# A change to a kernel

A Trainium2 kernel in raw Bass. Each change is traced through the code before it is run; then its result is given, and at the end why.

## The inputs

The reference program's inputs, by name, type and shape:

~~~text
x: float32 [8, 2048, 128]
adj: float32 [2048, 2048]
L0_gnn_Theta1: float32 [640, 128]
L0_gnn_bias: float32 [128]
L1_gnn_w: float32 [128, 128]
L1_gnn_a_src: float32 [128]
L1_gnn_a_dst: float32 [128]
~~~

## The kernel

This version passes the check below. Parts that the changes do not touch are left out, as marked.

~~~python
import concourse.bass as bass
from concourse import mybir
from contextlib import ExitStack
F32 = mybir.dt.float32
F32R = mybir.dt.float32r
BF16 = mybir.dt.bfloat16
I32 = mybir.dt.int32
ALU = mybir.AluOpType
ACT = mybir.ActivationFunctionType
AX = mybir.AxisListType
RMAX = bass.bass_isa.ReduceOp.max
P = 128
B, N, D = 8, 2048, 128
HB = B // 2
W = HB * D
NT = N // P
Q = 4
KQ = NT // Q
EPS = 1e-5
SLOPE = 0.2
NW = 4
NG = NT // NW
PER = 3
NB = -(-NT // PER)
GC = D + 1
GE = D + 2
GB = HB - 1
SPAN = 64.0
FAR = 1e30
DMA = 16
def wait_alone(eng, sem, value, passed):
    eng.wait_ge(sem, value)
    eng.sem_inc(passed, 1)
def wait(eng, sem, value):
    if not isinstance(value, int) or value > 0:
        eng.wait_ge(sem, value)
TILES = 8
CHUNKS = 2 * TILES
MT = 4
PRODUCTS = 14
LAST = PRODUCTS * CHUNKS
RAW = ((0, 0), (0, 1), (0, 0), (1, 1), (1, 1), (1, 0), (0, 1), (0, 0), (0, 1), None, None, (1, 1), None, None)
SUMS = {2: 0, 3: 1, 5: 2, 6: 3}
STORED = {9: 0, 10: 1, 12: 2, 13: 3}
SECOND_RAW = {2: (1, 0), 5: (1, 1)}
SECOND_SUM = {3: 0, 6: 1}
MASKS = {0: 0, 1: 1, 4: 2, 10: 3}
MASK_BLOCK = ((0, 0), (0, 1), (1, 1), (1, 0))
APART = 10
HOMES = (dict(Z11=2, Z21=1, Z12=5, Z22=4, R12=0, R11=3, R22=2, R21=1),
         dict(Z11=3, Z21=1, Z12=0, Z22=2, R12=5, R11=4, R22=3, R21=1))
ADDS = (0, 1, 1, 2, 1, 2, 1)
CLOSING = (1, 4, 5, 6)
JOBS = 2 * NT
def job_place(j):
    if j < NT:
        return 0, j
    return 1, (j - NT) // 2 + TILES * ((j - NT) % 2)
def project_slot(j):
    return j - 2
def done_slot(n, m):
    return n * CHUNKS + TILES * (m // MT + 1)
def closing_place(i):
    m = i % TILES
    return ((0, m), (0, TILES + m), (1, TILES + m), (1, m))[i // TILES % 4]
def closing_slot(i):
    group, m = divmod(i, TILES)
    return done_slot(7 * (group // 4) + CLOSING[group % 4], m) + m % MT
def closing_index(n, m):
    return (4 * (n // 7) + CLOSING.index(n % 7)) * TILES + m
def c_slot(v):
    return closing_slot(JOBS + v) + v % MT
def parts_slot(n, k):
    if n == 0:
        return k - 1
    return (n - 1) * CHUNKS + TILES + k + 1
def x_slot(v):
    return c_slot(v) - 1
def turn_slot(n, k):
    return NT + 2 * k + 1 if n == 2 else (n - 1) * CHUNKS + k + 2
def bank_turn(n, m):
    return n * TILES + m
def acc_bank(n, m):
    if n < 2:
        return m % MT
    if n < 7:
        return (bank_turn(n, m) + MT) % 8
    return bank_turn(n, m) % 5
def acc_before(n, m):
    bank = acc_bank(n, m)
    for turn in range(bank_turn(n, m) - 1, -1, -1):
        if acc_bank(*divmod(turn, TILES)) == bank:
            return divmod(turn, TILES)
    return None
def added_count(n, m):
    pair, p = divmod(n, 7)
    return TILES * (sum(ADDS) * pair + sum(ADDS[:p])) + ADDS[p] * (m + 1)
def layers(nc, wide, x, adj, theta, bias, gw, a_src, a_dst, z_dram, s_dram, mt_dram, x1_dram, g_dram, ds_dram, pad_dram, out):
    ctx = ExitStack()
    with ctx:
        def sb(name, shape, dt=F32):
            return ctx.enter_context(nc.sbuf_tensor(name, shape, dt))
        def sem(name):
            return ctx.enter_context(nc.semaphore(name))
        with nc.sbuf_tensor("blocks", [P, 6, TILES, W], F32) as blocks:
# ... lines 106 to 110 left out
        with nc.sbuf_tensor("parts", [P, TILES, 2, W], F32R) as parts:
# ... lines 112 to 122 left out
        with nc.sbuf_tensor("mask", [P, Q, KQ * P], BF16) as mask, nc.sbuf_tensor("mask_t", [P, Q, KQ * P], BF16) as mask_t:
# ... lines 124 to 128 left out
        ident = sb("ident", [P, P])
# ... lines 130 to 134 left out
        sd = sb("sd", [P, 4, HB])
        rstd = sb("rstd", [P, 4, HB])
        nmr = sb("nmr", [P, 4, HB])
        eps_t = sb("eps_t", [P, 1])
        eps_root = sb("eps_root", [P, 1])
        dm = sb("dm", [P, 2, 7])
        span = sb("span", [P, 2])
        rq = sb("rq", [P, 2, 2, NT])
        rden = sb("rden", [P, NT])
        ps = ctx.enter_context(nc.psum_tensor("ps", [P, 8, 512], F32))
        PS_T, PS_Z2, PS_Z1, PS_Z0 = 4, 5, 6, 7
        PS_TC, PS_G = 5, (6, 7)
        second = xt[:, :, :, :].rearrange("p s b f -> p s (b f)")
        s_b = [s_b0[:, :], a_raw[:, :, :].rearrange("p q c -> p (q c)")]
        x1 = [x1_t[:, e] for e in range(2)]
        g = [g0[:, :, :], g1[:, :, :]]
        z_flat = z_st[:, :, :, :].rearrange("p e a w -> p (e a w)")
        g_st = [g_st0[:, :, :], z_flat[:, 0:HB * GE].rearrange("p (b c) -> p b c", b=HB)]
        pad = t_cat[0:DMA, 0, :]
        th = z_flat[:, 0:5 * D].rearrange("p (m d) -> p m d", m=5)
        w_t = g_st0[:, 0, 0:D]
        a_cols = g_st0[:, 0, D:D + 2]
# ... lines 157 to 169 left out
        ht_ready = sem("ht_ready")
# ... lines 171 to 175 left out
        g_staged = sem("g_staged")
# ... lines 177 to 187 left out
        chunk_used = sem("chunk_used")
# ... lines 189 to 198 left out
        mask_ready = sem("mask_ready")
        mask_turned = [sem(f"mask_turned{q}") for q in range(Q)]
        mask_out = [sem(f"mask_out{q}") for q in range(Q)]
        mt_in = [sem(f"mt_in{k}") for k in range(NG)]
        g_in = [sem(f"g_in{e}") for e in range(2)]
        s_in = [sem(f"s_in{e}") for e in range(2)]
        x1_in = [sem(f"x1_in{e}") for e in range(2)]
        own_max = sem("own_max")
        all_max = sem("all_max")
        passed = sem("passed")
        guard = sem("guard")
        r_done = sem("r_done")
        factors = sem("factors")
        span_done = sem("span_done")
        clipped = sem("clipped")
        t_ready = sem("t_ready")
        g_scaled = sem("g_scaled")
        w_ready = sem("w_ready")
        w_used = sem("w_used")
# ... lines 218 to 231 left out
        def adjacency(block, r):
            i, j = block
            return adj_v[TILES * j + r % TILES, :, 2 * i + r // TILES, :]
        def home(n, name):
            return blocks[:, HOMES[n // 7][name]]
        def factor_tile(n, k):
            name = ("Z11", "Z21", "Z12", "Z12", "Z21", "Z12", "Z22")[n % 7]
            return home(n, name)[:, k, :]
        def acc(n, m):
            return ps[:, acc_bank(n, m), :]
        def await_tile(eng, n, m):
            if m % MT < MT - 1:
                eng.wait_ge(tile_done, (2 * n + m // MT) * (MT - 1) + m % MT + 1)
            else:
                eng.wait_ge(chunk_used, done_slot(n, m))
        def c_bank(v):
            return PS_TC if c_slot(v) + 5 < LAST - 1 else PS_G[0]
        def mask_place(c):
            n, r = divmod(c, CHUNKS)
            i, j = MASK_BLOCK[MASKS[n]]
            return TILES * i + MT * (r // TILES), (TILES * j + r % TILES) * P
        def mask_count(c):
            n, r = divmod(c, CHUNKS)
            return MASKS[n] * CHUNKS + r + 1
        def sum_count(c):
            n, r = divmod(c, CHUNKS)
            return SUMS[n] * CHUNKS + r + 1
        def slot_uses(order, c):
            return order * (CHUNKS // Q) + c % CHUNKS // Q + 1
        block = ctx.enter_context(nc.Block())
        @block.sync
        def _(sp):
            def load_x(j):
                s = j % 4
                if j >= 4:
                    sp.wait_ge(h_ready, j - 3)
                if j < JOBS:
                    half, t = job_place(j)
                else:
                    half, t = closing_place(j)
                    if j < JOBS + 4:
                        sp.wait_ge(sum_ready, len(SUMS) * CHUNKS)
                    else:
                        sp.wait_ge(x1_out[s], (j - JOBS) // 4 * DMA)
                    if j == JOBS + TILES:
                        sp.wait_ge(mask_ready, len(MASKS) * CHUNKS)
                sp.dma_start(xt[:, s], x_v[half, t]).then_inc(x_in[s], DMA)
# ... lines 279 to 309 left out
            def store_sum(c):
                n, r = divmod(c, CHUNKS)
                sp.wait_ge(sum_ready, sum_count(c))
                sp.dma_start(s_dram[SUMS[n], r], a_raw[:, c % Q, :]).then_inc(sum_out[c % Q], DMA)
            def turn_mask(c):
                q = c % Q
                uses = slot_uses(MASKS[c // CHUNKS], c)
                sp.wait_ge(mask_ready, mask_count(c))
                if uses > 1:
                    sp.wait_ge(mask_out[q], (uses - 1) * DMA)
                sp.dma_start_transpose(mask_t[:, q, :].rearrange("c (k p) -> c k p", k=KQ),
                                       mask[:, q, :]).then_inc(mask_turned[q], DMA)
            def store_mask(c):
                q = c % Q
                w, column = mask_place(c)
                sp.wait_ge(mask_turned[q], slot_uses(MASKS[c // CHUNKS], c) * DMA)
                sp.dma_start(mt_dram[w:w + MT, :, column:column + P].rearrange("w c p -> c w p"),
                             mask_t[:, q, :].rearrange("c (w p) -> c w p", w=MT)).then_inc(mask_out[q], DMA)
            def load_z(i):
                half, t = closing_place(i)
                hop, s = i // JOBS, i % 2
                j = t if half == 0 else NT + 2 * (t % TILES) + t // TILES
                sp.wait_ge(z_out[hop][j % 2], (j // 2 + 1) * DMA)
                if i >= 2:
                    sp.wait_ge(closed, i - 1)
                sp.dma_start(zin[:, s, :], z_dram[half, hop, t]).then_inc(z_in[s], DMA)
# ... lines 336 to 349 left out
            def load_gs(half, k, e):
                sp.dma_start(g[e], g_v[half, k]).then_inc(g_in[e], DMA)
                sp.dma_start(s_b[e], s_v[half, k].partition_broadcast(P)).then_inc(s_in[e], DMA)
            def load(half, k, e, seq):
                sp.wait_ge(batch_out, (half * HB + k) + 1)
                load_gs(half, k, e)
                sp.wait_ge(stored[e], seq * DMA + DMA)
                sp.dma_start(x1[e], x1_v[half, k]).then_inc(x1_in[e], DMA)
            for j in range(4):
                load_x(j)
                if j == 0:
                    sp.dma_start(th[:, :, :], theta.rearrange("(m f) o -> f m o", f=D)).then_inc(theta_in, DMA)
                    sp.dma_start(bias_b[:, :], bias.partition_broadcast(P)).then_inc(theta_in, DMA)
            for c in range(Q):
                load_chunk(c)
            sp.dma_start(w_ext[:, 0:D], gw).then_inc(w_in, DMA)
            sp.dma_start(a_cols[:, 0:1], a_dst.rearrange("(f a) -> f a", a=1)).then_inc(w_in, DMA)
            sp.dma_start(a_cols[:, 1:2], a_src.rearrange("(f a) -> f a", a=1)).then_inc(w_in, DMA)
            for c in range(3, LAST + 13):
                if 0 <= c - 3 < LAST and (c - 3) // CHUNKS in SUMS:
# ... lines 370 to 395 left out
                if c == 230:
                    sp.wait_ge(split_ready, LAST)
                    load_gs(0, 1, 1)
            for x1_stored in x1_out:
# ... lines 400 to 416 left out
        def _(pool):
            nc.gpsimd.memset(ident[:, :], 0.0).then_inc(ident_ready, 1)
            pool.wait_ge(ident_ready, 1)
            nc.gpsimd.affine_select(out=ident[:, :], in_=ident[:, :], compare_op=ALU.not_equal, fill=1.0,
                                    base=0, pattern=[[-1, P]], channel_multiplier=1).then_inc(ident_ready, 1)
            def make_mask(c):
                n, q = c // CHUNKS, c % Q
                uses = slot_uses(MASKS[n], c)
                if n == APART:
                    pool.wait_ge(second_in[q], slot_uses(len(SUMS), c) * DMA)
                    a = second[:, q, :]
                else:
                    pool.wait_ge(a_in[q], (c // Q + 1) * DMA)
                    a = a_raw[:, q, :]
                if uses > 1:
                    pool.wait_ge(mask_turned[q], (uses - 1) * DMA)
                nc.gpsimd.tensor_scalar(mask[:, q, :], a, 0.0, None, ALU.is_gt).then_inc(mask_ready, 1)
            def make_sum(c):
                n, q = c // CHUNKS, c % Q
                pool.wait_ge(a_in[q], (c // Q + 1) * DMA)
                pool.wait_ge(second_in[q], slot_uses(SUMS[n], c) * DMA)
                nc.gpsimd.tensor_tensor(a_raw[:, q, :], a_raw[:, q, :], second[:, q, :],
                                        ALU.add if n == 5 else ALU.subtract).then_inc(sum_ready, 1)
            def close(i):
                group, m = divmod(i, TILES)
                n, s = 7 * (group // 4) + CLOSING[group % 4], i % 2
                tile = home(n, ("R11", "R21", "R22", "R12")[group % 4])[:, m, :]
                pool.wait_ge(added, added_count(n, m))
                pool.wait_ge(z_in[s], (i // 2 + 1) * DMA)
                nc.gpsimd.tensor_tensor(tile, tile, zin[:, s, :], ALU.add).then_inc(closed, 1)
            def store_z(j):
                half, t = job_place(j)
                e = j % 2
                pool.wait_ge(z1_staged, j + 1)
                pool.dma_start(z_dram[half, 0, t], z_st[:, e, 0, :]).then_inc(z_out[0][e], DMA)
                pool.wait_ge(z0_staged, j + 1)
                pool.dma_start(z_dram[half, 1, t], z_st[:, e, 1, :]).then_inc(z_out[1][e], DMA)
            def store_x1(v):
                half, t = closing_place(v)
                s = v % 4
                pool.wait_ge(x1_ready, v + 1)
                pool.dma_start(x1_dram[half, t], xt[:, s].rearrange("p b f -> p (b f)")).then_inc(x1_out[s], DMA)
            def store_c(v):
                half, t = closing_place(v)
                e = v % 2
                pool.wait_ge(g_staged, v + 1)
                if v == NT:
                    pool.wait_ge(ds_turned, 1)
                nc.gpsimd.tensor_copy(ds_keep[:, :, :, t].rearrange("p k b -> p b k"), g_st[e][:, :, D:GE]).then_inc(ds_kept, 1)
                pool.dma_start(g_dram[half, t], g_st[e].rearrange("p b c -> p (b c)")).then_inc(g_out[e], DMA)
            def store_ds(half):
                pool.wait_ge(ds_staged, half + 1)
                pool.dma_start(ds_dram[half], ds_row[:, :]).then_inc(ds_out, DMA)
            def reduce_max(b, e):
                wait_alone(pool, own_max, b * 2 + 2, passed)
                nc.gpsimd.partition_all_reduce(dm[:, e, 2:4], dm[:, e, 0:2], P, RMAX).then_inc(all_max, 1)
            def store(b, e):
                pool.wait_ge(batch_out, b + 3)
                pool.dma_start(out_v[b], x1[e]).then_inc(stored[e], DMA)
            for s in range(-5, LAST + NT):
# ... lines 477 to 490 left out
                        store_c(v)
                if s == 200:
                    pool.wait_ge(projected, JOBS)
                    nc.gpsimd.memset(pad, 0.0).then_inc(pad_ready, 1)
                    pool.wait_ge(pad_ready, 1)
                    for e in range(2):
                        pool.dma_start(pad_dram[e], pad).then_inc(stored[e], DMA)
                if s == 210:
                    store_ds(0)
                if s == 213:
                    reduce_max(0, 0)
                if s == 231:
                    reduce_max(1, 1)
            store_ds(1)
            with pool.Fori(0, B // 2 - 1) as i:
                for e in range(2):
                    store(i * 2 + e, e)
                    reduce_max(i * 2 + (e + 2), e)
            store(B - 2, 0)
            for e in range(2):
                pool.wait_ge(stored[e], (B // 2 - e) * DMA + DMA)
        @block.scalar
        def _(act):
            def high(c):
                n, q = c // CHUNKS, c % Q
                if n in SUMS:
                    act.wait_ge(sum_ready, sum_count(c))
                else:
                    act.wait_ge(a_in[q], (c // Q + 1) * DMA)
                if c >= Q:
                    act.wait_ge(chunk_used, c - Q + 1)
                nc.scalar.activation(a_hi[:, q].rearrange("p k c -> p (k c)"), a_raw[:, q, :],
                                     ACT.Copy).then_inc(hi_ready, 1)
            def copy_product(n, m):
                await_tile(act, n, m)
                nc.scalar.activation(home(n, "R12")[:, m, :], acc(n, m), ACT.Copy).then_inc(copied, 1)
            def deviation(j):
                s = j % 4
                act.wait_ge(var_ready, j + 1)
                nc.scalar.activation(sd[:, s, :], mv[:, s, :, 1], ACT.Sqrt, bias=eps_t[:, :]).then_inc(sd_ready, 1)
            def normalise(j):
                s = j % 4
                act.wait_ge(norm_ready, j + 1)
                if j >= 2:
                    act.wait_ge(transposed, j - 1)
                for b in range(HB):
                    done = nc.scalar.activation(h[:, j % 2, D * b:D * (b + 1)], xt[:, s, b, :], ACT.Relu,
                                                bias=nmr[:, s, b:b + 1], scale=rstd[:, s, b:b + 1])
                done.then_inc(h_ready, 1)
            def copy_ht(j, bank):
                act.wait_ge(transposed, j + 1)
                if j >= 2:
                    act.wait_ge(projected, j - 1)
                nc.scalar.activation(ht[:, j % 2, :], ps[:, bank, :], ACT.Copy).then_inc(ht_ready, 1)
            def keep_z2(j):
                half, t = job_place(j)
                tile = home(0, ("Z11", "Z21", "Z12", "Z22")[2 * half + t // TILES])[:, t % TILES, :]
                act.wait_ge(projected, j + 1)
                nc.scalar.activation(tile, ps[:, PS_Z2, :], ACT.Copy).then_inc(z2_ready, 1)
            def stage_z1(j):
                e = j % 2
                act.wait_ge(projected, j + 1)
                if j >= 2:
                    act.wait_ge(z_out[0][e], j // 2 * DMA)
                nc.scalar.activation(z_st[:, e, 0, :], ps[:, PS_Z1, :], ACT.Copy).then_inc(z1_staged, 1)
            def high_part(n, k):
                if n < 2:
                    act.wait_ge(z2_ready, TILES * n + k + 1)
                elif n == 6:
                    act.wait_ge(z2_ready, JOBS)
                elif n == 7:
                    act.wait_ge(closed, closing_index(1, k) + 1)
                elif n == 8:
                    act.wait_ge(closed, closing_index(4, k) + 1)
                elif n == 13:
                    act.wait_ge(closed, closing_index(5, k) + 1)
                else:
                    act.wait_ge(turned, (n // 7 * 4 + n % 7 - 2) * TILES + k + 1)
                if n >= 1:
                    act.wait_ge(chunk_used, (n - 1) * CHUNKS + TILES + k + 1)
                nc.scalar.activation(parts[:, k, 0, :], factor_tile(n, k), ACT.Copy).then_inc(part_hi, 1)
            def stage_g(v):
                e = v % 2
                act.wait_ge(projected, JOBS + v + 1)
                if v >= 2:
                    act.wait_ge(ds_kept, v - 1)
                    act.wait_ge(g_out[e], v // 2 * DMA)
                if v == 1:
                    for z_stored in z_out[0] + z_out[1]:
                        act.wait_ge(z_stored, JOBS // 2 * DMA)
                nc.scalar.activation(g_st[e][:, 0:GB, :].rearrange("p b c -> p (b c)"), ps[:, PS_G[0], 0:GB * GE], ACT.Copy)
                nc.scalar.activation(g_st[e][:, GB, :], ps[:, PS_G[1], 0:GE], ACT.Copy).then_inc(g_staged, 1)
            def stage_ds(half, bank):
                act.wait_ge(ds_turned, half + 1)
                if half:
                    act.wait_ge(ds_out, DMA)
                nc.scalar.activation(ds_row[:, :], ps[:, bank, 0:P], ACT.Copy).then_inc(ds_staged, 1)
            def factor(i, e):
                b = i * 2 + e
                act.wait_ge(guard, b * 3 + 3)
                nc.scalar.activation(rq[:, e, 0, :], g[e][:, :, D], ACT.Exp, bias=dm[:, e, 5:6], scale=1 - SLOPE).then_inc(r_done, 1)
                nc.scalar.activation(rq[:, e, 1, :], g[e][:, :, D], ACT.Exp, bias=dm[:, e, 6:7], scale=SLOPE).then_inc(r_done, 1)
                act.wait_ge(r_done, b * 2 + 2)
                nc.scalar.activation(g[e][:, :, D], g[e][:, :, D], ACT.Exp, bias=dm[:, e, 6:7],
                                     scale=SLOPE).then_inc(factors, 1)
                act.wait_ge(clipped, b + 1)
                nc.scalar.activation(s_b[e], s_b[e], ACT.Exp, bias=dm[:, e, 5:6],
                                     scale=SLOPE - 1).then_inc(t_ready, 1)
            act.sem_inc(bank_free, NB + 1)
            act.wait_ge(set_up, 1)
            nc.scalar.activation(eps_root[:, :], eps_t[:, :], ACT.Sqrt)
            for s in range(-7, LAST + NT):
                if 0 <= s + 3 < LAST:
                    high(s + 3)
                for n in (0, 7):
                    for m in range(TILES):
                        if done_slot(n, m) == s:
                            copy_product(n, m)
                for j in range(JOBS):
                    if project_slot(j) == s:
                        copy_ht(j, PS_T)
                for j in range(JOBS):
                    if project_slot(j) == s - 1:
                        keep_z2(j)
                        stage_z1(j)
                for k in range(TILES):
                    if parts_slot(0, k) == s:
                        high_part(0, k)
                for j in range(JOBS):
                    if project_slot(j) == s + 2:
                        normalise(j)
                for j in range(JOBS):
                    if project_slot(j) == s + 3:
                        deviation(j)
                for v in range(JOBS):
                    if c_slot(v) == s - 6:
                        copy_ht(JOBS + v, c_bank(v))
                for v in range(JOBS):
                    if c_slot(v) == s - 3:
                        deviation(JOBS + v)
                for n in range(1, PRODUCTS):
                    for k in range(TILES):
                        if parts_slot(n, k) == s:
                            high_part(n, k)
                for v in range(JOBS):
                    if c_slot(v) == s - 7:
                        stage_g(v)
                for v in range(JOBS):
                    if c_slot(v) == s - 4:
                        normalise(JOBS + v)
                if s == 209:
                    stage_ds(0, PS_TC)
                if s == 219:
                    factor(0, 0)
                if s == 234:
                    factor(0, 1)
            stage_ds(1, PS_G[1])
            def divide(i, e):
                b = i * 2 + e
                act.wait_ge(batch_out, b + 2)
                for k in range(NB):
                    act.wait_ge(inv_done, b * NB + (k + 1))
                    for t in range(k * PER, min(NT, (k + 1) * PER)):
                        col = GC * (t - k * PER)
                        last = nc.scalar.activation(scaled[:, t, :], ps[:, k, col:col + D], ACT.Copy, scale=rden[:, t:t + 1])
                    last.then_inc(bank_free, 1)
# ... lines 657 to 667 left out
        def _(dve):
            def low(c):
                q = c % Q
                dve.wait_ge(hi_ready, c + 1)
                nc.vector.tensor_tensor(a_lo[:, q].rearrange("p k c -> p (k c)"), a_raw[:, q, :],
                                        a_hi[:, q].rearrange("p k c -> p (k c)").bitcast(F32),
                                        ALU.subtract).then_inc(split_ready, 1)
            def low_part(n, k):
                dve.wait_ge(part_hi, TILES * n + k + 1)
                nc.vector.tensor_tensor(parts[:, k, 1, :], factor_tile(n, k), parts[:, k, 0, :].bitcast(F32),
                                        ALU.subtract).then_inc(part_ready, 1)
# ... lines 679 to 718 left out
            def stats(j):
                s = j % 4
                for b in range(HB):
                    last = nc.vector.bn_stats(bst[:, s, b, :], xt[:, s, b, :])
                last.then_inc(bn_done, 1)
                dve.wait_ge(bn_done, j + 1)
                for b in range(HB):
                    last = nc.vector.bn_aggr(mv[:, s, b, :], bst[:, s, b, :])
                last.then_inc(var_ready, 1)
            def stats_a(j):
                dve.wait_ge(x_in[j % 4], (j // 4 + 1) * DMA)
                stats(j)
            def norms(j):
                s = j % 4
                dve.wait_ge(sd_ready, j + 1)
                nc.vector.reciprocal(rstd[:, s, :], sd[:, s, :]).then_inc(rstd_done, 1)
                dve.wait_ge(rstd_done, j + 1)
                nc.vector.scalar_tensor_tensor(nmr[:, s, :], mv[:, s, :, 0], -1.0, rstd[:, s, :],
                                               ALU.mult, ALU.mult).then_inc(norm_ready, 1)
            def stage_z0(j):
                e = j % 2
                dve.wait_ge(projected, j + 1)
                if j >= 2:
                    dve.wait_ge(z_out[1][e], j // 2 * DMA)
                z0 = ps[:, PS_Z0, :].rearrange("p (b f) -> p b f", b=HB)
                nc.vector.tensor_tensor(z_st[:, e, 1, :].rearrange("p (b f) -> p b f", b=HB), z0,
                                        bias_b[:, :].unsqueeze(1).broadcast_to([P, HB, D]), ALU.add).then_inc(z0_staged, 1)
            def residual(v):
                j = JOBS + v
                s = j % 4
                group, m = divmod(j, TILES)
                n = 7 + CLOSING[group % 4]
                tile = home(n, ("R11", "R21", "R22", "R12")[group % 4])[:, m, :]
                dve.wait_ge(closed, j + 1)
                dve.wait_ge(x_in[s], (j // 4 + 1) * DMA)
                xs = xt[:, s].rearrange("p b f -> p (b f)")
                nc.vector.scalar_tensor_tensor(xs, tile, 0.0, xs, ALU.max, ALU.add).then_inc(x1_ready, 1)
                dve.wait_ge(x1_ready, v + 1)
                stats(j)
            def own(i, e):
                dve.wait_ge(g_in[e], i * DMA + DMA)
                nc.vector.reduce_max(dm[:, e, 0:1], g[e][:, :, D], AX.X).then_inc(own_max, 1)
                nc.vector.tensor_reduce(dm[:, e, 1:2], g[e][:, :, D], AX.X, ALU.min, negate=True).then_inc(own_max, 1)
            def clip(i, e):
                b = i * 2 + e
                dve.wait_ge(all_max, b + 1)
                for slot, by in ((4, -1.0), (5, SLOPE - 1), (6, -SLOPE)):
                    nc.vector.tensor_scalar(dm[:, e, slot:slot + 1], dm[:, e, 2:3], by, None, ALU.mult).then_inc(guard, 1)
                nc.vector.tensor_tensor(span[:, 0:1], dm[:, e, 2:3], dm[:, e, 3:4], ALU.add).then_inc(span_done, 1)
                dve.wait_ge(span_done, b * 2 + 2)
                nc.vector.tensor_tensor(span[:, 1:2], span[:, 1:2], span[:, 0:1], ALU.max).then_inc(span_done, 1)
                dve.wait_ge(s_in[e], i * DMA + DMA)
                dve.wait_ge(guard, b * 3 + 3)
                nc.vector.tensor_scalar(s_b[e], s_b[e], dm[:, e, 4:5], None, ALU.max).then_inc(clipped, 1)
            def scale(i, e):
                dve.wait_ge(factors, i * 2 + (e + 1))
                nc.vector.tensor_tensor(g[e][:, :, 0:D], g[e][:, :, 0:D],
                                        rq[:, e, 1, :].unsqueeze(2).broadcast_to([P, NT, D]),
                                        ALU.mult).then_inc(g_scaled, 1)
            def weights(i, e, jj, slots):
                b = i * 2 + e
                dve.wait_ge(t_ready, b + 1)
                dve.wait_ge(mt_in[jj], NW * DMA)
                for u in slots:
                    dve.wait_ge(w_used, b * NT + jj * NW + (u + 1))
                    nc.vector.scalar_tensor_tensor(wt[:, u, :], s_b[e], rq[:, e, 0, bass.ds(jj * NW + u, 1)],
                                                   mt[:, jj * NW + u, :], ALU.max, ALU.mult).then_inc(w_ready, 1)
            def finish(i, e, last):
                b = i * 2 + e
                dve.wait_ge(x1_in[e], i * DMA + DMA)
                def add(k):
                    dve.wait_ge(bank_free, b * NB + (NB + k + 2))
                    tiles = slice(k * PER, min(NT, (k + 1) * PER))
                    nc.vector.tensor_tensor(x1[e][:, tiles], scaled[:, tiles, :], x1[e][:, tiles], ALU.add).then_inc(part_out, 1)
                for k in range(NB):
# ... lines 794 to 796 left out
                    else:
                        dve.wait_ge(w_used, b * NT + (NT + NW))
                    nc.vector.reciprocal(rden[:, first:first + n],
                                         ps[:, k, 0:n * GC].rearrange("p (n c) -> p n c", n=n)[:, :, D]).then_inc(inv_done, 1)
                    if last and k >= 2:
                        add(k - 2)
# ... lines 803 to 817 left out
                if not last:
                    scale(*nxt)
                    weights(*nxt, 0, range(NW - 1))
                finish(i, e, last)
                if not last:
                    weights(*nxt, 0, range(NW - 1, NW))
            dve.sem_inc(batch_out, 2)
            nc.vector.memset(span[:, 1:2], 0.0).then_inc(span_done, 1)
            nc.vector.memset(eps_t[:, :], EPS).then_inc(set_up, 1)
            for s in range(-7, LAST + NT):
                for n in range(PRODUCTS):
                    for m in range(TILES):
                        if n % 7 and done_slot(n, m) == s:
                            add_product(n, m)
                for j in range(JOBS):
                    if project_slot(j) == s + 2:
                        norms(j)
                for v in range(JOBS):
                    if c_slot(v) == s - 4:
# ... lines 837 to 853 left out
                if s == -4:
# ... lines 855 to 858 left out
                    nc.vector.tensor_tensor(t_cat[:, 2, :], th[:, 0, :], t_cat[:, 0, :], ALU.subtract).then_inc(set_up, 1)
                    dve.wait_ge(set_up, 4)
                    nc.vector.tensor_scalar(t_cat[:, 0, :], t_cat[:, 0, :], 2.0, None, ALU.mult).then_inc(set_up, 1)
                if s == 30:
                    dve.wait_ge(w_done, 1)
                    nc.vector.tensor_copy(w_t, ps[:, PS_T, 0:D]).then_inc(set_up, 1)
                if s == 31:
                    dve.wait_ge(w_done, 2)
                    nc.vector.tensor_copy(w_ext[:, D:D + 2], ps[:, PS_Z2, 0:2]).then_inc(set_up, 1)
                if s == 213:
                    own(0, 0)
                if s == 218:
                    clip(0, 0)
                if s == 220:
                    scale(0, 0)
                if 221 <= s < 221 + NW:
                    u = s - 221
                    dve.wait_ge(chunk_used, LAST - TILES + 2 * u + 2)
                    weights(0, 0, 0, range(u, u + 1))
                elif 221 + NW <= s < 221 + NT:
                    jj, u = divmod(s - 221, NW)
                    weights(0, 0, jj, range(u, u + 1))
                if s == 229:
                    own(0, 1)
                if s == 233:
                    clip(0, 1)
                if s == 236:
                    scale(0, 1)
                if s >= 221 + NT:
                    u = s - 221 - NT
                    weights(0, 1, 0, range(u, u + 1))
                for v in range(JOBS):
                    if c_slot(v) == s - 2:
                        residual(v)
            finish(0, 0, False)
            weights(0, 1, 0, range(NW - 1, NW))
            batch(0, 1)
            with dve.Fori(1, B // 2 - 1) as i:
                for e in range(2):
# ... lines 898 to 903 left out
        def _(pe):
            def transposes(j, bank):
                pe.wait_ge(h_ready, j + 1)
                if j > 0:
                    pe.wait_ge(ht_ready, j)
                if bank == PS_G[0]:
                    pe.wait_ge(g_staged, j - JOBS)
                for b in range(HB):
                    last = nc.tensor.transpose(ps[:, bank, D * b:D * (b + 1)], h[:, j % 2, D * b:D * (b + 1)], ident[:, :])
                last.then_inc(transposed, 1)
            def project_a(j):
                pe.wait_ge(ht_ready, j + 1)
                if j > 0:
                    pe.wait_ge(z2_ready, j)
                    pe.wait_ge(z1_staged, j)
                    pe.wait_ge(z0_staged, j)
                for b in range(HB):
                    h_t = ht[:, j % 2, D * b:D * (b + 1)]
                    for m, bank in enumerate((PS_Z2, PS_Z1, PS_Z0)):
                        last = nc.tensor.matmul(ps[:, bank, D * b:D * (b + 1)], h_t, t_cat[:, m, :], start=True, stop=True)
                last.then_inc(projected, 1)
            def project_c(v):
                j = JOBS + v
                pe.wait_ge(ht_ready, j + 1)
                if v >= 1:
                    pe.wait_ge(g_staged, v)
                for b in range(HB):
                    col = GE * (b % GB)
                    last = nc.tensor.matmul(ps[:, PS_G[b // GB], col:col + GE], ht[:, j % 2, D * b:D * (b + 1)], w_ext[:, :],
                                            start=True, stop=True)
                last.then_inc(projected, 1)
            def turn_ds(half, bank):
                pe.wait_ge(ds_kept, (half + 1) * NT)
                if half:
                    pe.wait_ge(g_staged, JOBS)
                else:
                    pe.wait_ge(ht_ready, JOBS + 18)
                nc.tensor.transpose(ps[:, bank, 0:P], ds_keep[:, :, :, :].rearrange("p k b t -> p (k b t)"),
                                    ident[:, :]).then_inc(ds_turned, 1)
            def open_bank(n, m):
                before = acc_before(n, m)
# ... lines 945 to 957 left out
            def chunk(c):
# ... lines 959 to 965 left out
                for mm in range(MT):
# ... lines 967 to 972 left out
                    if k == TILES - 1 and mm < MT - 1:
                        last.then_inc(tile_done, 1)
                last.then_inc(chunk_used, 1)
            def group(b, e, jj, first=False, final=False, slots=range(NW)):
                for u in slots:
                    pe.wait_ge(w_ready, b * NT + jj * NW + (u + 1))
                    for t in range(NT):
                        opens = first and u == 0 and t % PER == 0
                        if opens:
                            pe.wait_ge(bank_free, b * NB + (t // PER + 2))
                        col = GC * (t % PER)
                        last = nc.tensor.matmul(ps[:, t // PER, col:col + GC], wt[:, u, P * t:P * (t + 1)],
                                                g[e][:, jj * NW + u, 0:GC], start=opens, stop=True, skip_group_check=True)
                        if final and u == NW - 1 and t % PER == PER - 1:
                            last.then_inc(bank_done, 1)
                    last.then_inc(w_used, 1)
            pe.sem_inc(w_used, NW)
            pe.wait_ge(ident_ready, 2)
            for s in range(-3, LAST + NT):
# ... lines 992 to 1005 left out
                        transposes(j, PS_T)
                for j in range(JOBS):
                    if project_slot(j) == s:
                        project_a(j)
                for v in range(JOBS):
                    if c_slot(v) == s - 6:
                        project_c(v)
                if s == 209:
                    pe.wait_ge(ds_staged, 1)
                for v in range(JOBS):
                    if c_slot(v) == s - 5:
                        transposes(JOBS + v, c_bank(v))
                if s == 29:
                    pe.wait_ge(w_in, 3 * DMA)
                    pe.wait_ge(ht_ready, JOBS)
                    nc.tensor.transpose(ps[:, PS_T, 0:D], w_ext[:, 0:D], ident[:, :]).then_inc(w_done, 1)
                if s == 30:
                    pe.wait_ge(set_up, 6)
                    pe.wait_ge(z2_ready, JOBS)
                    nc.tensor.matmul(ps[:, PS_Z2, 0:2], w_t, a_cols, start=True, stop=True).then_inc(w_done, 1)
                if s == 208:
                    turn_ds(0, PS_TC)
            def rest(b, e):
                with pe.Fori(1, NG - 1) as jj:
                    group(b, e, jj)
                group(b, e, NG - 1, final=True)
            def batch(b, e):
                pe.wait_ge(g_scaled, b + 1)
                group(b, e, 0, first=True)
                rest(b, e)
            with pe.Fori(0, B // 2 - 1) as i:
                for e in range(2):
                    batch(i * 2 + (e + 1), 1 - e)
            batch(B - 1, 1)
def layer1_wide(nc, wide, adj, x1_dram, g_dram, ds_dram, out):
    ctx = ExitStack()
    with ctx:
        def sb(name, shape, dt=F32):
            return ctx.enter_context(nc.sbuf_tensor(name, shape, dt))
        def sem(name):
            return ctx.enter_context(nc.semaphore(name))
        CH = 512 // P
# ... lines 1048 to 1054 left out
        ident = sb("ident_wide", [P, P])
        neg = sb("neg_max", [P, 1])
        den = sb("den", [P, 2])
        ps = ctx.enter_context(nc.psum_tensor("wide_ps", [P, 8, 512], F32))
# ... lines 1059 to 1070 left out
        STEPS = 7
# ... lines 1072 to 1077 left out
        def where_wide(eng, body):
            flag = eng.value_load(wide[0:1, 0:1], min_val=0, max_val=1)
            with eng.If(flag > 0):
                with eng.Fori(0, 2) as half:
                    with eng.Fori(0, HB) as k:
                        body(half, k)
        @block.sync
        def _(sp):
            def batch(half, k):
                sp.dma_start(g_all[:, :, :], g_v[half, k]).then_inc(batch_in, DMA)
                sp.dma_start(d_b[:, :], d_v[half, k].partition_broadcast(P)).then_inc(batch_in, DMA)
                with sp.Fori(0, NT) as t:
                    n = (half * HB + k) * NT + t
                    sp.dma_start(am[:, :], adj_v[t]).then_inc(rows_in, DMA)
                    sp.dma_start(x1[:, :], x1_v[half, k, t]).then_inc(rows_in, DMA)
                    sp.wait_ge(result, n + 1)
                    sp.dma_start(out_v[half, k, t], x1[:, :]).then_inc(result_out, DMA)
                    wait_alone(sp, result_out, n * DMA + DMA, result_seen)
            where_wide(sp, batch)
        @block.gpsimd
        def _(pool):
            nc.gpsimd.memset(ident[:, :], 0.0).then_inc(ident_made, 1)
            pool.wait_ge(ident_made, 1)
            nc.gpsimd.affine_select(out=ident[:, :], in_=ident[:, :], compare_op=ALU.not_equal, fill=1.0,
                                    base=0, pattern=[[-1, P]], channel_multiplier=1).then_inc(ident_made, 1)
        @block.scalar
        def _(act):
            def batch(half, k):
                with act.Fori(0, NT) as t:
                    n = (half * HB + k) * NT + t
                    act.wait_ge(score_step, n * STEPS + STEPS)
                    nc.scalar.activation(e[:, :], e[:, :], ACT.Exp, bias=neg[:, :]).then_inc(weights_made, 1)
            where_wide(act, batch)
        @block.vector
        def _(dve):
            def batch(half, k):
                with dve.Fori(0, NT) as t:
                    n = (half * HB + k) * NT + t
                    def step(number, instruction):
                        instruction.then_inc(score_step, 1)
                        dve.wait_ge(score_step, n * STEPS + number)
# ... lines 1119 to 1125 left out
                    step(6, nc.vector.tensor_tensor(e[:, :], e[:, :], far[:, :], ALU.add))
                    nc.vector.tensor_reduce(neg[:, :], e[:, :], AX.X, ALU.max, negate=True).then_inc(score_step, 1)
                    dve.wait_ge(weights_made, n + 1)
                    nc.vector.tensor_tensor(e[:, :], e[:, :], am[:, :], ALU.mult).then_inc(masked, 1)
                    dve.wait_ge(masked, n * 3 + 1)
                    nc.vector.reduce_sum(den[:, 0:1], e[:, :], AX.X).then_inc(masked, 1)
                    dve.wait_ge(masked, n * 3 + 2)
                    nc.vector.reciprocal(den[:, 1:2], den[:, 0:1]).then_inc(masked, 1)
# ... lines 1134 to 1158 left out
def build(nc, x, adj, theta, bias, gw, a_src, a_dst, out):
    pad_dram = nc.dram_tensor("pad", (2, DMA, D), F32).ap()
    z_dram = nc.dram_tensor("z_scratch", (2, 2, NT, P, W), F32).ap()
    s_dram = nc.dram_tensor("sum_scratch", (len(SUMS), CHUNKS, P, KQ * P), F32).ap()
    mt_dram = nc.dram_tensor("mask_scratch", (NT, P, N), BF16).ap()
    x1_dram = nc.dram_tensor("x1_scratch", (2, NT, P, W), F32).ap()
    g_dram = nc.dram_tensor("g_scratch", (2, NT, P, HB * GE), F32).ap()
    ds_dram = nc.dram_tensor("ds_scratch", (2, 2 * HB * NT, P), F32).ap()
    with nc.sbuf_tensor("wide", [P, 1], I32) as wide:
        layers(nc, wide, x, adj, theta, bias, gw, a_src, a_dst, z_dram, s_dram, mt_dram, x1_dram, g_dram, ds_dram, pad_dram, out)
        layer1_wide(nc, wide, adj, x1_dram, g_dram, ds_dram, out)
INPUTS = ["x", "adj", "L0_gnn_Theta1", "L0_gnn_bias", "L1_gnn_w", "L1_gnn_a_src", "L1_gnn_a_dst"]
def kernel(**inputs):
    import numpy as np
    import concourse.bacc as bacc
    from concourse.bass_utils import run_bass_kernel_spmd
    nc = bacc.Bacc("TRN2", target_bir_lowering=False, num_devices=1)
    arrays = {f"in_{n}": np.ascontiguousarray(inputs[n]) for n in INPUTS}
    aps = [nc.dram_tensor(n, a.shape, mybir.dt.from_np(a.dtype), kind="ExternalInput").ap() for n, a in arrays.items()]
    out = nc.dram_tensor("out", (B, N, D), F32, kind="ExternalOutput").ap()
    build(nc, *aps, out)
    return run_bass_kernel_spmd(nc, [arrays], core_ids=[0]).results[0]["out"]
~~~

## The check

Each version is built for the chip and then run in the instruction-level simulator with its race detector on. The run must end, and the outputs must be finite and agree with the reference within bounds. A version can fail by a data race, a semaphore race, a deadlock, NaN or inf, wrong values, a read of memory that it has not written, or a refusal by the build. The simulator fills memory that was never written with NaN and refuses most reads of bytes that still belong to an earlier tile.

## Change 1, to the kernel above

~~~diff
--- before.py
+++ after.py
@@ -47,6 +47,7 @@
 MASKS = {0: 0, 1: 1, 4: 2, 10: 3}
 MASK_BLOCK = ((0, 0), (0, 1), (1, 1), (1, 0))
 APART = 10
+CLOSE_LATE = 98
 HOMES = (dict(Z11=2, Z21=1, Z12=5, Z22=4, R12=0, R11=3, R22=2, R21=1),
          dict(Z11=3, Z21=1, Z12=0, Z22=2, R12=5, R11=4, R22=3, R21=1))
 ADDS = (0, 1, 1, 2, 1, 2, 1)
@@ -65,6 +66,8 @@
     return ((0, m), (0, TILES + m), (1, TILES + m), (1, m))[i // TILES % 4]
 def closing_slot(i):
     group, m = divmod(i, TILES)
+    if TILES <= i < JOBS:
+        return CLOSE_LATE + i
     return done_slot(7 * (group // 4) + CLOSING[group % 4], m) + m % MT
 def closing_index(n, m):
     return (4 * (n // 7) + CLOSING.index(n % 7)) * TILES + m
@@ -141,9 +144,13 @@
         span = sb("span", [P, 2])
         rq = sb("rq", [P, 2, 2, NT])
         rden = sb("rden", [P, NT])
+        ones = sb("ones", [2, P])
+        top = sb("top", [2, 1])
+        top_diag = sb("top_diag", [2, 2])
         ps = ctx.enter_context(nc.psum_tensor("ps", [P, 8, 512], F32))
         PS_T, PS_Z2, PS_Z1, PS_Z0 = 4, 5, 6, 7
         PS_TC, PS_G = 5, (6, 7)
+        TURN, SPREAD = 256, 384
         second = xt[:, :, :, :].rearrange("p s b f -> p s (b f)")
         s_b = [s_b0[:, :], a_raw[:, :, :].rearrange("p q c -> p (q c)")]
         x1 = [x1_t[:, e] for e in range(2)]
@@ -205,6 +212,9 @@
         x1_in = [sem(f"x1_in{e}") for e in range(2)]
         own_max = sem("own_max")
         all_max = sem("all_max")
+        own_turned = sem("own_turned")
+        top_ready = sem("top_ready")
+        top_spread = sem("top_spread")
         passed = sem("passed")
         guard = sem("guard")
         r_done = sem("r_done")
@@ -357,7 +367,7 @@
                 sp.dma_start(x1[e], x1_v[half, k]).then_inc(x1_in[e], DMA)
             for j in range(4):
                 load_x(j)
-                if j == 0:
+                if j == 1:
                     sp.dma_start(th[:, :, :], theta.rearrange("(m f) o -> f m o", f=D)).then_inc(theta_in, DMA)
                     sp.dma_start(bias_b[:, :], bias.partition_broadcast(P)).then_inc(theta_in, DMA)
             for c in range(Q):
@@ -497,9 +507,7 @@
                         pool.dma_start(pad_dram[e], pad).then_inc(stored[e], DMA)
                 if s == 210:
                     store_ds(0)
-                if s == 213:
-                    reduce_max(0, 0)
-                if s == 231:
+                if s == 228:
                     reduce_max(1, 1)
             store_ds(1)
             with pool.Fori(0, B // 2 - 1) as i:
@@ -600,7 +608,7 @@
             act.wait_ge(set_up, 1)
             nc.scalar.activation(eps_root[:, :], eps_t[:, :], ACT.Sqrt)
             for s in range(-7, LAST + NT):
-                if 0 <= s + 3 < LAST:
+                if 0 <= s < LAST - 3:
                     high(s + 3)
                 for n in (0, 7):
                     for m in range(TILES):
@@ -616,31 +624,33 @@
                 for k in range(TILES):
                     if parts_slot(0, k) == s:
                         high_part(0, k)
+                for v in range(JOBS):
+                    if c_slot(v) == s - 7:
+                        stage_g(v)
+                for v in range(JOBS):
+                    if c_slot(v) == s - 6:
+                        copy_ht(JOBS + v, c_bank(v))
                 for j in range(JOBS):
                     if project_slot(j) == s + 2:
                         normalise(j)
                 for j in range(JOBS):
                     if project_slot(j) == s + 3:
                         deviation(j)
-                for v in range(JOBS):
-                    if c_slot(v) == s - 6:
-                        copy_ht(JOBS + v, c_bank(v))
-                for v in range(JOBS):
-                    if c_slot(v) == s - 3:
-                        deviation(JOBS + v)
+                if s < 0 <= s + 3:
+                    high(s + 3)
                 for n in range(1, PRODUCTS):
                     for k in range(TILES):
                         if parts_slot(n, k) == s:
                             high_part(n, k)
                 for v in range(JOBS):
-                    if c_slot(v) == s - 7:
-                        stage_g(v)
+                    if c_slot(v) == s - 3:
+                        deviation(JOBS + v)
                 for v in range(JOBS):
                     if c_slot(v) == s - 4:
                         normalise(JOBS + v)
                 if s == 209:
                     stage_ds(0, PS_TC)
-                if s == 219:
+                if s == 217:
                     factor(0, 0)
                 if s == 234:
                     factor(0, 1)
@@ -759,6 +769,14 @@
                 dve.wait_ge(g_in[e], i * DMA + DMA)
                 nc.vector.reduce_max(dm[:, e, 0:1], g[e][:, :, D], AX.X).then_inc(own_max, 1)
                 nc.vector.tensor_reduce(dm[:, e, 1:2], g[e][:, :, D], AX.X, ALU.min, negate=True).then_inc(own_max, 1)
+            def top_of_all():
+                dve.wait_ge(own_turned, 1)
+                nc.vector.reduce_max(top[:, :], ps[0:2, PS_G[1], TURN:TURN + P], AX.X).then_inc(top_ready, 1)
+                dve.wait_ge(top_ready, 2)
+                nc.vector.tensor_scalar(top_diag[:, :], ident[0:2, 0:2], top[:, 0:1], None, ALU.mult).then_inc(top_ready, 1)
+            def keep_top():
+                dve.wait_ge(top_spread, 1)
+                nc.vector.tensor_copy(dm[:, 0, 2:4], ps[:, PS_G[1], SPREAD:SPREAD + 2]).then_inc(all_max, 1)
             def clip(i, e):
                 b = i * 2 + e
                 dve.wait_ge(all_max, b + 1)
@@ -824,6 +842,7 @@
             dve.sem_inc(batch_out, 2)
             nc.vector.memset(span[:, 1:2], 0.0).then_inc(span_done, 1)
             nc.vector.memset(eps_t[:, :], EPS).then_inc(set_up, 1)
+            nc.vector.memset(ones[:, :], 1.0).then_inc(top_ready, 1)
             for s in range(-7, LAST + NT):
                 for n in range(PRODUCTS):
                     for m in range(TILES):
@@ -865,27 +884,33 @@
                 if s == 31:
                     dve.wait_ge(w_done, 2)
                     nc.vector.tensor_copy(w_ext[:, D:D + 2], ps[:, PS_Z2, 0:2]).then_inc(set_up, 1)
+                if s == 212:
+                    own(0, 0)
                 if s == 213:
-                    own(0, 0)
-                if s == 218:
+                    top_of_all()
+                if s == 214:
+                    keep_top()
+                if s == 216:
                     clip(0, 0)
-                if s == 220:
+                if s == 219:
                     scale(0, 0)
-                if 221 <= s < 221 + NW:
-                    u = s - 221
+                if 220 <= s < 220 + NW - 1:
+                    u = s - 220
                     dve.wait_ge(chunk_used, LAST - TILES + 2 * u + 2)
                     weights(0, 0, 0, range(u, u + 1))
-                elif 221 + NW <= s < 221 + NT:
-                    jj, u = divmod(s - 221, NW)
+                if s == LAST:
+                    dve.wait_ge(chunk_used, LAST)
+                if LAST <= s < LAST + NT - NW + 1:
+                    jj, u = divmod(s - LAST + NW - 1, NW)
                     weights(0, 0, jj, range(u, u + 1))
-                if s == 229:
+                if s == 228:
                     own(0, 1)
                 if s == 233:
                     clip(0, 1)
-                if s == 236:
+                if s == 235:
                     scale(0, 1)
-                if s >= 221 + NT:
-                    u = s - 221 - NT
+                if s >= LAST + NT - NW + 1:
+                    u = s - (LAST + NT - NW + 1)
                     weights(0, 1, 0, range(u, u + 1))
                 for v in range(JOBS):
                     if c_slot(v) == s - 2:
@@ -1025,6 +1050,13 @@
                     nc.tensor.matmul(ps[:, PS_Z2, 0:2], w_t, a_cols, start=True, stop=True).then_inc(w_done, 1)
                 if s == 208:
                     turn_ds(0, PS_TC)
+                if s == 212:
+                    pe.wait_ge(own_max, 2)
+                    nc.tensor.transpose(ps[0:2, PS_G[1], TURN:TURN + P], dm[:, 0, 0:2], ident[:, :]).then_inc(own_turned, 1)
+                if s == 213:
+                    pe.wait_ge(top_ready, 3)
+                    nc.tensor.matmul(ps[:, PS_G[1], SPREAD:SPREAD + 2], ones[:, :], top_diag[:, :],
+                                     start=True, stop=True).then_inc(top_spread, 1)
             def rest(b, e):
                 with pe.Fori(1, NG - 1) as jj:
                     group(b, e, jj)
~~~

### Trace

1. The diff, in order.
 - `CLOSE_LATE = 98`: `closing_slot(i)` becomes 98+i for i = 8..31.
 - New SBUF tensors are `ones` [2,P], `top` [2,1] and `top_diag` [2,2]. `TURN, SPREAD = 256, 384` are columns of PSUM bank 7.
 - New semaphores are `own_turned`, `top_ready` and `top_spread`.
 - SP: the theta and bias loads move to j == 1.
 - Pool: `reduce_max(0, 0)` goes, and `reduce_max(1, 1)` moves to 228.
 - ACT: `high`, `stage_g`, `copy_ht`, `deviation` and `factor(0, 0)` are reordered.
 - DVE: `top_of_all` and `keep_top` are added. `own`, `clip`, `scale` and `weights` move.
 - PE: a transpose of `dm` at 212 and a matmul at 213, both into bank 7.

2. Late closing. Are the slots still monotone? Group 0 ends at `done_slot(1,7)+3` = 35. i = 8 gives 106, i = 16 gives 114 and i = 31 gives 129. i = 32 has n = 8, so `done_slot(8,0)` = 136. The old slot for i = 31 was 112+3 = 115, so every late close still follows its product.

3. Who needs these closes? `high_part(8,k)` waits for `closing_index(4,k)+1` = 9+k at slot 121+k, and that close is at 106+k. `high_part(13,k)` needs 17+k at 201+k. `turn_slot(9,k)` = 130+k, while group 3 closes at 122+k. The body of `turn_factor` and the callers of `load_z` are left out. `load_z` itself waits `closed, i - 1` before reusing `zin`, and `close` waits for `z_in`. The printed lines give no cycle. `c_slot` uses only i >= 32 and does not move.

4. ACT's `high`. At s = -3, -2, -1 it issues chunks 0, 1, 2 later in the slot. From s = 0 to 220 it issues chunks 3..223. Each chunk appears once, in order. The early slots now run `normalise` and `deviation` first. At s = -3 these are j = 1 and j = 2, whose inputs come from x tiles. Some DVE callers are unseen, and no printed line makes those statistics wait for chunk 0.

5. ACT's `stage_g` and `copy_ht`. `done_slot` is a multiple of 8, and v%4 + m%4 = 2(m%4), so every `c_slot` is even. `stage_g` therefore falls in odd slots and `copy_ht` in even ones. The swap puts `stage_g(v)` before `deviation` in an odd slot. It waits for `projected`, issued on PE a slot earlier, so no cycle forms.

6. The theta move changes only DMA issue order. `theta_in` still counts the same two transfers.

7. The new operands. `ones` [2,128] and `top_diag` [2,2] contract over K = 2 and give [128,2]. The transpose of `dm[:, 0, 0:2]` gives [2,128], in fp32. DVE writes `ones` (`top_ready` 1), `top` (2) and `top_diag` (3). DVE waits for 2 before it reads `top`, and PE waits for 3. The result is the maximum and the negated minimum in every partition, as `clip` expects in `dm[:, 0, 2:4]`. `start=True` clears bank 7's bits, but no accumulation is open there. All of this closes.

8. `own_max` and `all_max`. PE waits `own_max` 2 after both `own` instructions. DVE makes `all_max` 1. Pool makes 2 only after `own_max` reaches 4, which DVE produces at 228, after `clip(0, 0)` has passed its wait. No second increment can meet the first wait.

9. The weights. s = 220, 221, 222 give u = 0, 1, 2 with `chunk_used` 218, 220, 222. At s = 224 the wait is for 224, then jj = 0, u = 3. At s = 236, divmod(15, 4) gives the last one. Slots 237..239 issue u = 0, 1, 2 of batch 1, and the line after `finish` issues u = 3. Coverage is complete, and `scale(0, 1)` at 235 follows `factor` at 234 through `factors`.

10. Bank 7 at slot 212. What else uses it? v = 19 has i = 51, so `closing_slot` = 200+3 = 203 and `c_slot` = 206. PE runs `project_c(19)` at 212, writing `ps[:, PS_G[1], 0:130]`, and increments `projected`. ACT's `stage_g(19)` at 213 waits for that and reads bank 7, columns 0:130. In the same PE slot, after `project_c(19)`, comes the transpose into `ps[0:2, PS_G[1], 256:384]`.

11. Does anything hold that transpose until `g_staged` is 20? Its only new wait is `pe.wait_ge(own_max, 2)`. `own(0, 0)` waits for `g_in[0]`, the load of batch 0 of half 0, which comes from earlier tiles. `project_c(19)` waited only for `g_staged` 19. The next PE wait for 20 is in `project_c(20)`: `c_slot` 208, PE slot 214. The transpose comes before it. DVE's `norms` for v = 20 at 212 needs `deviation` at ACT's slot 211, also before `stage_g(19)`. So ACT's read of bank 7 and PE's write to it are unordered, in quadrant 0. The matmul at 213 covers all four quadrants, and its chain runs through DVE alone.

12. The other side. `keep_top` reads bank 7 on DVE at slot 214. `project_c(20)` waits for `ht_ready` and `g_staged` 20, neither of which depends on `all_max`. PE may write columns 0:130 of bank 7 while DVE reads 384:386. `top_of_all` reading beside `stage_g(19)` is likewise unordered.

13. Do disjoint columns save it? No byte overlaps: 0:130, 256:384 and 384:386. The Trainium skill's PSUM page says a collision is by bank and quadrant, disjoint columns included, with reads against reads counted, and asks for guards by bank. Columns 256 and 384 guard bytes only.

14. Weighing. Values, counts and slots close where printed. The ranking has one fault: unordered accesses of PE, ACT and DVE to bank 7 around slots 212 to 214, present in the dependency graph whatever the timing. The doubt is whether the detector works by bank or by bytes; by bytes the version would pass. The forecast is a bank conflict reported as a data race.

Verdict before the run: it fails with a data race (chance of passing: 37 in 100).

### Result

The version failed with a data race.

~~~text
PsumBankConflict: PSUM bank conflict (core 0): Activation READ(ps) and the earlier PE WRITE(ps) both use PSUM bank 7, partitions 0-31, and nothing orders them: the earlier instruction is PE instruction #3232 and engine Activation is only synchronized with PE instructions through #3231.
Prior Instruction I-11839 :  PE Matmult wait:S[own_max]>=2 out=[dt.float32@ps_set+3840:[[4096, 2], [1, 128]]] in=[dt.float32@ident_set:[[128, 128], [1, 128]], dt.float32@dm_set:[[14, 128], [1, 2]]] start_tensor_calc=True stop_tensor_calc=True is_transpose=True tile_size=(128, 32) tile_position=(0, 0)  update:S[own_turned]++1
Current Instruction I-4516 : ACT Activation out=[dt.float32@z_st_set+390:[[2048, 128], [1, 130]]] in=[dt.float32@ps_set+3584:[[4096, 128], [1, 130]], 0, 1, 0] func=ActivationFunctionType.Copy  update:S[g_staged]++1
~~~

## Trying a fix

Steps 10 to 12 found this. I-11839, waiting `own_max` 2, is the 212 transpose; I-4516, the 130-column read, is `stage_g(19)`. The transpose needs `g_staged` 20; `project_c(20)` needs `all_max` 1. That closes bank 7 on both sides, the DVE reads included.

~~~diff
--- before.py
+++ after.py
@@ -953,4 +953,6 @@
                 if v >= 1:
                     pe.wait_ge(g_staged, v)
+                if v == 20:
+                    pe.wait_ge(all_max, 1)
                 for b in range(HB):
                     col = GE * (b % GB)
@@ -1051,5 +1053,6 @@
                 if s == 208:
                     turn_ds(0, PS_TC)
-                if s == 212:
+                if s == 213:
+                    pe.wait_ge(g_staged, 20)
                     pe.wait_ge(own_max, 2)
                     nc.tensor.transpose(ps[0:2, PS_G[1], TURN:TURN + P], dm[:, 0, 0:2], ident[:, :]).then_inc(own_turned, 1)
~~~

Bank 7 is then handed from `stage_g(19)` to the transpose, `top_of_all`, the matmul, `keep_top` and `project_c(20)`. At slot 213, ACT's `high(216)` needs only `chunk_used` 213, likely already issued, and DVE reaches `keep_top` without `project_c(20)`. The risk is a cycle through left-out callers, or a second fault from late closing or the moved loads. Chance of passing: 77 in 100.

The patched version passed the check.

The run confirms that the version with both orders passes in the simulator; it was not run on a chip. The patch cures the fault and keeps bank 7. It gives up the slot 212 transpose and the freedom of `project_c(20)` to start before `keep_top`. The move to slot 213 was not tested apart from the waits. "needs only `chunk_used` 213" is false: `high(216)` also waits for `a_in[0]` 880. "Likely already issued" guesses at left-out lines.

## Why change 1 failed

The rule is that of the Trainium skill's PSUM page: accesses by two engines are kept apart by bank and 32-partition quadrant, so disjoint columns do not help. Before the change the maximum was taken on Pool in SBUF, and `project_c`'s `g_staged` wait guarded bank 7.

A run on a chip could go wrong too (not run): the PSUM page says that when such accesses collide, the reads mostly return wrong data and the run ends with status 1004.

The trace in hindsight. The forecast before the first run was right. Steps 10 and 11 decided it, and they hold. The read goes to `z_st_set+390`, the fourth row of 130 in the odd buffer, which fits v = 19. The result settles the doubt in step 14: the checker works by bank and quadrant, not by bytes. The further pairs in step 12, `keep_top` against `project_c(20)` and `top_of_all` against `stage_g(19)`, were not reported, but follow from the same printed waits. The patched version orders both. Step 3 leaves the body of `turn_factor` and the callers of `load_z` open, and step 4 some DVE callers. The patched version keeps those edits and passed, so no deadlock came from them in that run.

To carry over. When a small product is put into spare columns of a PSUM bank that another engine still evacuates, list every access to that bank and quadrant around the slot. Check that the new write is ordered after the earlier read, and the next write after the new read, by a direct wait or through a chain of waits.
